# A change to a kernel

A Trainium2 kernel in raw Bass. Each change is traced through the code before it is run; then its result is given, and at the end why.

## The inputs

The reference program's inputs, by name, type and shape:

~~~text
x: float32 [8, 256, 128]
ctx_1024: float32 [8, 512, 128]
mask_1x1xSxS2_ff0: float32 [1, 1, 256, 512]
L0_xattn_Wq: float32 [128, 128]
L0_xattn_Wk: float32 [128, 128]
L0_xattn_Wv: float32 [128, 128]
L0_xattn_Wo: float32 [128, 128]
L0_ffn_gate_w: float32 [16, 128]
L0_ffn_bias_e: float32 [16]
L0_ffn_up_w: float32 [16, 64, 128]
L0_ffn_down_w: float32 [16, 128, 64]
L0_ffn_shared_up: float32 [256, 128]
L0_ffn_shared_down: float32 [128, 256]
L1_xattn_W: float32 [128, 256]
L1_xattn_b: float32 [128]
L1_ffn_w_router: float32 [128, 8]
L1_ffn_w_up: float32 [7, 128, 512]
L1_ffn_w_gate: float32 [7, 128, 512]
L1_ffn_w_down: float32 [7, 512, 128]
L1_ffn_ws_up: float32 [128, 512]
L1_ffn_ws_gate: float32 [128, 512]
L1_ffn_ws_down: float32 [512, 128]
L2_xattn_Wq: float32 [128, 128]
L2_xattn_bq: float32 [128]
L2_xattn_Aq: float32 [16, 128]
L2_xattn_Bq: float32 [128, 16]
L2_xattn_Wf: float32 [256, 128]
L2_xattn_bf: float32 [256]
L2_xattn_Af: float32 [16, 128]
L2_xattn_Bf: float32 [256, 16]
L2_xattn_Wp: float32 [128, 128]
L2_xattn_bp: float32 [128]
L2_xattn_Ap: float32 [16, 128]
L2_xattn_Bp: float32 [128, 16]
L2_ffn_gate: float32 [128, 8]
L2_ffn_experts_w1: float32 [8, 128, 512]
L2_ffn_experts_w2: float32 [8, 512, 128]
L2_ffn_experts_w3: float32 [8, 128, 512]
L3_xattn_Wq: float32 [128, 128]
L3_xattn_bq: float32 [128]
L3_xattn_Wk: float32 [128, 128]
L3_xattn_bk: float32 [128]
L3_xattn_Wv: float32 [128, 128]
L3_xattn_bv: float32 [128]
L3_xattn_Wo: float32 [128, 128]
L3_xattn_bo: float32 [128]
L3_ffn_expert_sel: float32 [64, 128]
L3_ffn_keys: float32 [64, 128, 128]
L3_ffn_values: float32 [64, 128, 128]
~~~

## The kernel

This version passes the check below. Parts that the changes do not touch are left out, as marked.

~~~python
from contextlib import ExitStack
import numpy as np
import concourse.bass as bass
from concourse import mybir
F32 = mybir.dt.float32
BF16 = mybir.dt.bfloat16
F16 = mybir.dt.float16
I32 = mybir.dt.int32
U32 = mybir.dt.uint32
ACT = mybir.ActivationFunctionType
ALU = mybir.AluOpType
AX = mybir.AxisListType
ds = bass.ds
P = 128
B = 8
TOK = 256
N = B * TOK
NT = N // P
TPB = TOK // P
# ... lines 20 to 22 left out
J = H // 2
# ... lines 24 to 50 left out
class Core:
    def __init__(self, nc, ctx):
# ... lines 53 to 60 left out
        self.ident_bf = self.sb("ident_bf", [P, P], BF16)
# ... lines 62 to 74 left out
        self.bank = [ctx.enter_context(nc.psum_tensor(f"bank{i}", [P, 512], F32)) for i in range(8)]
# ... lines 76 to 110 left out
def start_phase(c, arg):
    nc = c.nc
    loaded, const, moved = c.sem("x_loaded"), c.sem("const_ready"), c.sem("const_copied")
    with nc.Block() as block:
# ... lines 115 to 121 left out
        def _(pool):
            nc.gpsimd.memset(c.ident[:, :], 0.0).then_inc(const, 1)
            pool.wait_ge(const, 1)
            nc.gpsimd.affine_select(out=c.ident[:, :], in_=c.ident[:, :], compare_op=ALU.not_equal, fill=1.0,
                                    base=0, pattern=[[-1, P]], channel_multiplier=1).then_inc(const, 1)
        @block.vector
        def _(dve):
# ... lines 129 to 132 left out
            nc.vector.tensor_copy(c.ident_bf[:, :], c.ident[:, :]).then_inc(moved, 1)
# ... lines 134 to 190 left out
def attention_phase(c, layer, arg):
    nc = c.nc
    causal = layer == 2
    keys = 2 * P if causal else CTX
    kt_n = keys // P
    NA = NB = 1 if causal else 2
    SPAN = 384 if causal else 1024
    scale = float(D) ** -0.5
    tag = f"a{layer}_"
    with Phase(c, tag) as ph:
# ... lines 201 to 204 left out
        q_full = sb("q_full", [P, TOK], F32)
        k_part = sb("k_part", [P, PARTS, keys], BF16)
        q_part = sb("q_part", [P, PARTS, TOK], BF16)
        KS = sb("KS", [P, 2, J, keys], BF16)
        QS = sb("QS", [P, 2, J, TOK], BF16)
# ... lines 210 to 213 left out
        m_rows = sb("m_rows", [2 * PARTS * 4, 2, TOK], BF16)
        rsum = sb("rsum", [P, TPB, H], F32)
        oT = sb("oT", [P, 2, TOK], F32)
        attn = sb("attn", [P, TPB, P], F32)
        attnT = sb("attnT", [P, TOK], F32)
        k_dram = nc.dram_tensor(tag + "k_dram", [2, SLOTS, P, keys], BF16)
        q_dram = nc.dram_tensor(tag + "q_dram", [2, SLOTS, P, TOK], BF16)
        a_bank, b_bank, o_bank, misc, m_bank = c.bank[0:2], c.bank[2:4], c.bank[4:6], c.bank[6], c.bank[7]
        bfview = c.wb[:, :].bitcast(BF16)
        if causal:
# ... lines 224 to 237 left out
        LOADS = 16 * (5 if causal else 1)
        SETUP = 5 if causal else 7
# ... lines 240 to 254 left out
        parts_m, turned_m, rows_m = sem("parts_m"), sem("turned_m"), sem("rows_m")
# ... lines 256 to 261 left out
        def reach(eng, s, n):
            if n > 0:
                eng.wait_ge(s, n)
        def head(h):
            return h // 2, h % 2, 64 * (h % 2)
        def logits_slot(i, h):
            return (i, H - LAG + h) if h < LAG else (i + 1, h - LAG)
        LAG = 3
        GROUPS = H // 4
        WEIGH = 5 if causal else 4
# ... lines 272 to 274 left out
        with nc.Block() as block:
            @block.sync
            def _(sp):
# ... lines 278 to 291 left out
                def stack_in(b, g):
# ... lines 293 to 296 left out
                    for par in range(2):
                        rows = slice(64 * par, 64 * par + 64)
                        dst = slice(64 * par, 64 * par + QROWS)
                        for stack_of, dram in ((KS, k_dram), (QS, q_dram)):
                            slots_of = dram[p, :, rows, :].rearrange("s (d j) k -> s d j k", d=D)[:, :, 4 * g:4 * g + 4, :]
                            sp.dma_start(stack_of[dst, p, 4 * g:4 * g + 4, :], slots_of).then_inc(stack[p][g], 16)
                def aug_in(b, g):
                    p = b % 2
                    reach(sp, rows_m, 2 * b + g + 1)
# ... lines 306 to 308 left out
                if causal:
# ... lines 310 to 318 left out
                if not causal:
# ... lines 320 to 329 left out
                if not causal:
# ... lines 331 to 333 left out
                for i in range(B):
                    aug_in(i, 1)
                    if i + 3 < B:
                        reach(sp, proj_v, i + 2)
                        if not causal:
# ... lines 339 to 349 left out
            def _(pool):
# ... lines 351 to 382 left out
                if causal:
# ... lines 384 to 386 left out
                    nc.gpsimd.affine_select(out=diagonal, in_=diagonal, compare_op=ALU.is_ge, fill=-1e30,
                                            base=0, pattern=[[0, 2], [-1, P]], channel_multiplier=1).then_inc(setup_pool, 1)
                def cut(b, h):
                    reach(pool, exp_done, H * b + h + 1)
                    blocks = E[:, h % EBUFS, :].rearrange("k (n q) -> k n q", n=3)[:, 0::2, :]
                    nc.gpsimd.affine_select(out=blocks, in_=blocks, compare_op=ALU.is_ge, fill=0.0,
                                            base=0, pattern=[[0, 2], [1, P]], channel_multiplier=-1).then_inc(cut_done, 1)
                chain = Count(pool, pool_step)
                for b in range(2):
                    for op in split_k(chain, b) + split_q(chain, b):
                        op()
                    if b == 0 and not causal:
# ... lines 399 to 401 left out
                if causal:
                    cut(0, 0)
                for i in range(B):
# ... lines 405 to 407 left out
                    for h in range(1, H + 1):
                        if causal and h < H:
                            cut(i, h)
                        elif causal and i + 1 < B:
                            cut(i + 1, 0)
                        if h == LAG - 1:
# ... lines 414 to 417 left out
                        if h == LAG + 7 and i + 1 < B:
                            split_max(chain, i + 1, 0)
            @block.vector
            def _(dve):
# ... lines 422 to 424 left out
                nc.vector.memset(KS[:, :, :, :], 1.0).then_inc(rows_of_ones, 1)
                if causal:
# ... lines 427 to 451 left out
                def maximum(b, h):
# ... lines 453 to 457 left out
                    for t in range(TPB):
                        least = neg_max[:, g, t, col:col + 1]
                        if causal:
# ... lines 461 to 468 left out
                def keep_sums_at(b, it):
                    g = (it - WEIGH - kt_n) // 4
                    if not causal and (it - WEIGH - kt_n) % 4 == 0 and 0 <= g < GROUPS:
# ... lines 472 to 474 left out
                        nc.vector.tensor_copy(oT[:, G % 2, :], o_bank[G % 2][:, 0:TOK]).then_inc(kept_s, 1)
                def normalise(b, g):
                    G = GROUPS * b + g
                    reach(dve, turned_s, G + 1)
                    sums = o_bank[G % 2][:, TOK:2 * TOK].rearrange("q (t j c) -> q t j c", t=TPB, j=4)
# ... lines 480 to 489 left out
                def add_to_x(b):
                    reach(dve, out_o, b + 1)
                    xs = c.x[:, TPB * (b + 1):TPB * (b + 2), :]
                    nc.vector.tensor_tensor(xs, xs, misc[:, 0:TOK].rearrange("q (t d) -> q t d", t=TPB), ALU.add).then_inc(x_done, 1)
# ... lines 494 to 499 left out
                if not causal:
                    sum_ctx(0)
                    sum_ctx(1)
                for h in range(H - LAG + 1):
                    maximum(0, h)
                for i in range(B):
                    for h in range(1, H + 1):
# ... lines 507 to 513 left out
                        elif i + 1 < B:
                            maximum(i + 1, H - LAG)
                        if h == 9 and i > 0:
                            add_to_x(i - 1)
                        if h == 8 and i + 2 < B and not causal:
# ... lines 519 to 524 left out
            def _(act):
                def exps(b, h):
                    n = H * b + h
                    for u in range(NB):
# ... lines 529 to 531 left out
                        if causal:
# ... lines 533 to 535 left out
                def keep_k(b):
# ... lines 537 to 539 left out
                    bias = bias_qk[:, 1:2] if causal else 0.0
                    nc.scalar.activation(k_part[:, 0, :], misc[:, 0:keys], ACT.Identity, bias=bias)
                    nc.scalar.activation(k_full[:, :], misc[:, 0:keys], ACT.Identity, bias=bias).then_inc(full_k, 1)
                def keep_q(b):
# ... lines 544 to 546 left out
                    bias = bias_q[:, :] if causal else 0.0
                    nc.scalar.activation(q_part[:, 0, :], misc[:, 0:TOK], ACT.Identity, bias=bias, scale=scale)
                    nc.scalar.activation(q_full[:, :], misc[:, 0:TOK], ACT.Identity, bias=bias, scale=scale).then_inc(full_q, 1)
# ... lines 550 to 553 left out
                def keep_max(b, g):
                    reach(act, turned_m, 2 * b + g + 1)
                    reach(act, aug[(b - 1) % 2][g], 32 * ((b - 1) // 2 + 1))
                    nc.scalar.copy(m_rows[:, g, :], m_bank[:, :].bitcast(BF16)[0:2 * PARTS * 4, TOK * g:TOK * g + TOK]).then_inc(rows_m, 1)
                def keep_sums(b, g):
# ... lines 559 to 561 left out
                    nc.scalar.copy(oT[:, G % 2, :], o_bank[G % 2][:, 0:TOK]).then_inc(kept_s, 1)
                def keep_sums_at(b, it):
                    g = (it - WEIGH - kt_n) // 4
                    if causal and (it - WEIGH - kt_n) % 4 == 0 and 0 <= g < GROUPS:
                        keep_sums(b, g)
                def keep_o(b):
                    reach(act, turned_o, b + 1)
                    nc.scalar.copy(attnT[:, :], misc[:, 0:TOK]).then_inc(kept_o, 1)
                if causal:
# ... lines 571 to 580 left out
                for i in range(B):
                    for h in range(1, H + 1):
# ... lines 583 to 592 left out
                        if h == LAG + 1:
# ... lines 594 to 598 left out
                        if h == LAG + 9 and i + 1 < B:
                            keep_max(i + 1, 0)
                for it in range(H + 1, 2 * H):
                    keep_sums_at(B - 1, it)
                keep_o(B - 1)
            @block.tensor
            def _(pe):
                def project_k(b):
                    pe.wait_ge(ctx_in[b % 2], 16 * (b // 2 + 1))
                    nc.tensor.matmul(misc[:, 0:keys], w[:, 1, :], ctxT[:, b % 2, :], start=True, stop=True).then_inc(proj_k, 1)
                def project_q(b):
                    nc.tensor.matmul(misc[:, 0:TOK], w[:, 0, :], c.xnT[:, TOK * b:TOK * b + TOK], start=True, stop=True).then_inc(proj_q, 1)
                def project_v(b):
                    for t in range(kt_n):
                        out = misc[:, P * t:P * t + P]
                        last = nc.tensor.matmul(out, ctxT[:, b % 2, P * t:P * t + P], w[:, 2, :], start=True, stop=not causal)
                        if causal:
                            last = nc.tensor.matmul(out, c.ones[0:1, :], bias_row[0:1, 0, :], start=False, stop=True)
                    last.then_inc(proj_v, 1)
                def logits_qk(masked, b, h, t):
                    n = H * b + h
                    p = b % 2
                    j, _, row = head(h)
                    rows = slice(row, row + QROWS)
                    if causal:
                        reach(pe, max_done, 2 * n - 2)
                        for t in range(TPB):
                            out = a_bank[h % 2][:, P * t:P * t + P * (t + 1)]
                            last = nc.tensor.matmul(out, QS[rows, p, j, P * t:P * t + P], KS[rows, p, j, 0:P * (t + 1)], start=True, stop=True)
                        last.then_inc(logits_a, 1)
                        return
                    reach(pe, max_done, 2 * n + t - 1)
                    last = nc.tensor.matmul(a_bank[t][:, :], QS[rows, p, j, P * t:P * t + P], KS[rows, p, j, :], start=True, stop=True)
                    for m in range(PARTS if masked else 0):
                        last = nc.tensor.matmul(a_bank[t][:, :], c.ident_bf[:, :], mask_q[:, m, t, :], start=False, stop=True,
                                                skip_group_check=True)
                    last.then_inc(logits_a, 1)
                def logits_kq(masked, b, h, u):
                    n = NB * (H * b + h) + u
                    p = b % 2
                    j, _, row = head(h)
                    rows = slice(row, row + AUG)
                    reach(pe, exp_done, n - 1)
                    if causal:
                        out = b_bank[h % 2]
                        for t in range(TPB):
                            last = nc.tensor.matmul(out[:, 2 * P * t:2 * P + P * t], KS[rows, p, j, P * t:P * t + P], QS[rows, p, j, P * t:TOK],
                                                    start=True, stop=True)
                        last.then_inc(logits_b, 1)
                        return
                    for t in (2 * u, 2 * u + 1):
                        out = b_bank[u][:, TOK * (t % 2):TOK * (t % 2) + TOK]
                        last = nc.tensor.matmul(out, KS[rows, p, j, P * t:P * t + P], QS[rows, p, j, :], start=True, stop=True)
                        for m in range(PARTS if masked else 0):
                            last = nc.tensor.matmul(out, c.ident_bf[:, :], mask_k[:, m, t, :], start=False, stop=True,
                                                    skip_group_check=True)
                    last.then_inc(logits_b, 1)
                def weigh_v(b, g, k):
                    G = GROUPS * b + g
                    n = H * b + 4 * g + 4
                    if k == 0:
                        reach(pe, cut_done if causal else exp_done, n if causal else NB * n)
                        reach(pe, full_v, b + 1)
                        reach(pe, norm_done, G - 1)
                    for m in range(4):
                        h = 4 * g + m
                        first = P * k if causal else 0
                        at = 2 * P * k if causal else TOK * k
                        last = nc.tensor.matmul(o_bank[G % 2][32 * m:32 * m + PVC, first:TOK], V[:, b % 2, k, h, :],
                                                E[:, h % EBUFS, at:at + TOK - first], start=(k == 0), stop=(k == kt_n - 1))
                    if k == kt_n - 1:
                        last.then_inc(pv_done, 1)
                def turn_sums(b, g):
                    G = GROUPS * b + g
                    reach(pe, kept_s, G + 1)
                    for t in range(TPB):
                        last = nc.tensor.transpose(o_bank[G % 2][:, TOK + P * t:TOK + P * t + P], oT[:, G % 2, P * t:P * t + P], c.ident[:, :])
                    last.then_inc(turned_s, 1)
                def values_at(b, it):
                    for g in range(GROUPS):
                        k = it - WEIGH - 4 * g
                        if 0 <= k < kt_n:
# ... lines 681 to 686 stand in the diff
                    out = m_bank[:, :].bitcast(BF16)
                    for t in range(TPB):
                        last = nc.tensor.transpose(out[0:2 * PARTS * 4, TOK * g + P * t:TOK * g + P * t + P],
                                                   m_part[:, g, t, :, :, :].rearrange("q r m j -> q (r m j)"), c.ident_bf[:, :])
                    last.then_inc(turned_m, 1)
                def turn_o(b):
                    reach(pe, norm_done, GROUPS * (b + 1))
                    for t in range(TPB):
                        last = nc.tensor.transpose(misc[:, P * t:P * t + P], attn[:, t, :], c.ident[:, :])
                    last.then_inc(turned_o, 1)
                def project_o(b):
                    reach(pe, kept_o, b + 1)
                    for t in range(TPB):
                        out = misc[:, P * t:P * t + P]
                        last = nc.tensor.matmul(out, attnT[:, P * t:P * t + P], w[:, 3, :], start=True, stop=not causal)
                        if causal:
                            last = nc.tensor.matmul(out, c.ones[0:1, :], bias_row[0:1, 1, :], start=False, stop=True)
                    last.then_inc(out_o, 1)
                def heads_together(masked, b, h, ab, ah):
                    for u in range(2):
                        if u < NB and b is not None:
                            logits_kq(masked, b, h, u)
                        if u < NA and ab is not None:
                            logits_qk(masked, ab, ah, u)
                def program(masked):
                    if masked:
                        pe.wait_ge(mask_ready, 1)
                    pe.wait_ge(stack[0][0], 64)
                    for h in range(H - LAG):
                        if h == H // 2:
                            pe.wait_ge(stack[0][1], 64)
                        heads_together(masked, None, None, 0, h)
                        if h == 8:
                            turn_max(0, 0)
                    reach(pe, aug[0][0], 32)
                    heads_together(masked, 0, 0, 0, H - LAG)
                    for i in range(B):
                        for h in range(1, H + 1):
                            if h in (LAG, LAG + 8) and i + 1 < B:
                                pe.wait_ge(stack[(i + 1) % 2][(h - LAG) // 8], 64 * ((i + 1) // 2 + 1))
                            if h == 8:
                                reach(pe, aug[i % 2][1], 32 * (i // 2 + 1))
                            if h < H:
                                ab, ah = logits_slot(i, h)
                                heads_together(masked, i, h, ab if ab < B else None, ah)
                            elif i + 1 < B:
                                reach(pe, aug[(i + 1) % 2][0], 32 * ((i + 1) // 2 + 1))
# ... lines 734 to 739 stand in the diff
                                project_k(i + 2)
                            if h == 2 and i + 2 < B:
                                reach(pe, full_k, i + 3)
                                project_q(i + 2)
                            if h == LAG + 1:
                                turn_max(i, 1)
                            if h == 5 and i + 1 < B:
                                reach(pe, full_q, min(i + 3, B))
                                reach(pe, x_done, i - 1)
                                project_v(i + 1)
                            if h == 7 and i > 0:
                                reach(pe, full_v, min(i + 2, B))
                                turn_o(i - 1)
                            if h == 8 and i > 0:
                                project_o(i - 1)
                            if h == LAG + 9 and i + 1 < B:
                                turn_max(i + 1, 0)
                    for it in range(H + 1, 2 * H):
                        values_at(B - 1, it)
                    reach(pe, x_done, B - 1)
                    turn_o(B - 1)
                    project_o(B - 1)
                pe.wait_ge(loaded, LOADS)
                if causal:
                    for n, (a, b) in enumerate(((0, 0), (1, 1), (1, 2), (2, 3))):
                        last = nc.tensor.matmul(misc[:, P * n:P * n + P], lora_a[:, a, :], lora_b[:, b, :], start=True, stop=True)
                    last.then_inc(lora_done, 1)
                if causal:
                    pe.wait_ge(setup, SETUP)
                for b in range(2):
                    project_k(b)
                    reach(pe, full_k, b + 1)
                    project_q(b)
                    reach(pe, full_q, b + 1)
                project_v(0)
                pe.wait_ge(setup, SETUP)
                if causal:
                    program(False)
                else:
                    masked = pe.value_load(any_mask_i[0:1, 0:1], min_val=0, max_val=1)
                    with pe.If(masked > 0):
                        program(True)
                    with pe.Else():
                        program(False)
CHUNK = 512
NC = N // CHUNK
TPC = CHUNK // P
E0 = 16
HID0 = 8 + 2
def dense_block(c, ph, up, gate, down, weighted, router, hidden, first=0, chunks=NC):
    nc = c.nc
    tiles = len(up)
    order = list(range(weighted, tiles)) + list(range(weighted))
    RB = 3 if gate else 12
    r = ph.sb("relu", [P, RB, CHUNK], F32)
    prod = ph.sb("prod", [P, 2, CHUNK], F32)
    hT = hidden[:, 0:2 * tiles * CHUNK].rearrange("p (b i t) -> p b i t", b=2, i=tiles)
    up_bank, side_bank, down_bank = c.bank[0:2], c.bank[2:4], c.bank[4:6]
    sides = tiles if gate else weighted
    up_done, side_done, act_done, prod_done, h_done = (ph.sem(n) for n in ("up_done", "side_done", "act_done", "prod_done", "h_done"))
    down_done, x_done = ph.sem("down_done"), ph.sem("x_done")
    if gate:
        h_done = prod_done
    DOWN_AT = 1 if gate else 4
    X_AT = 3 if gate else 7
    def side_number(q, k):
        if gate:
            return tiles * q + k
        return None if order[k] >= weighted else weighted * q + k - (tiles - weighted)
    with nc.Block() as block:
        @block.sync
        def _(sp):
            router.loads(sp)
        @block.tensor
        def _(pe):
            def up_product(q, k):
                n, i = tiles * q + k, order[k]
                need(pe, act_done if not gate else prod_done, n - 1)
                rhs = c.xnT[:, CHUNK * (first + q):CHUNK * (first + q + 1)]
                nc.tensor.matmul(up_bank[n % 2][:, :], up[i], rhs, start=True, stop=True).then_inc(up_done, 1)
# ... lines 820 to 912 left out
class Router0:
# ... lines 914 to 947 left out
    def pe_weights(self, pe):
        nc, c = self.c.nc, self.c
        pe.wait_ge(self.ready, 1)
        for t in range(NT):
            out = c.bank[6 + t // 8][:, :].bitcast(BF16)[0:PARTS * E0, P * (t % 8):P * (t % 8) + P]
            last = nc.tensor.transpose(out, self.part[:, t, :, :].rearrange("p m e -> p (m e)"), c.ident_bf[:, :])
# ... lines 954 to 995 left out
        before = c.const[:, BEFORE_AT:BEFORE_AT + 16].rearrange("p (g h) -> p g h", g=4).unsqueeze(1).to_broadcast([P, NT, 4, 4])
# ... lines 997 to 1089 left out
def layer3_attention(c, arg):
    nc = c.nc
    KT = CTX // P
    with Phase(c, "a3_") as ph:
# ... lines 1094 to 1099 left out
        qT = sb("qT", [P, 2, TOK], F32)
# ... lines 1101 to 1106 left out
        probT = sb("probT", [P, KT, TOK], F32)
        headT = sb("headT", [P, TOK], F32)
# ... lines 1109 to 1126 left out
        with nc.Block() as block:
# ... lines 1128 to 1138 left out
            def _(pe):
                def project(b, p, g):
# ... lines 1141 to 1144 left out
                    nc.tensor.matmul(q_bank[:, 0:TOK], w[:, 0, :], c.xnT[:, ds(TOK * b, TOK)], start=True, stop=True).then_inc(proj_q, 1)
# ... lines 1146 to 1162 left out
                def weigh(b, p, g):
# ... lines 1164 to 1166 left out
                    for k in range(KT):
                        last = nc.tensor.matmul(o_bank[:, 0:TOK], v[:, p, k, :], probT[:, k, :], start=(k == 0), stop=(k == KT - 1))
                    last.then_inc(head_out, 1)
                def project_out(b, p, g):
                    pe.wait_ge(head_kept, b + 1)
                    for t in range(TPB):
                        last = nc.tensor.matmul(o_bank[:, TOK + P * t:TOK + P * t + P], headT[:, P * t:P * t + P], w[:, 3, :],
# ... lines 1174 to 1188 left out
            def _(act):
                def project(b, p, g):
# ... lines 1191 to 1194 left out
                    nc.scalar.activation(qT[:, p, :], q_bank[:, 0:TOK], ACT.Identity, bias=bias_q[:, :], scale=scale).then_inc(full_q, 1)
# ... lines 1196 to 1202 left out
                def step(b, p, g):
# ... lines 1204 to 1208 left out
                    nc.scalar.copy(headT[:, :], o_bank[:, 0:TOK]).then_inc(head_kept, 1)
# ... lines 1210 to 1218 left out
            def _(dve):
# ... lines 1220 to 1228 left out
                def step(b, p, g):
# ... lines 1230 to 1241 left out
                    for t in range(TPB):
                        xs = c.x[:, ds(TPB * b + TPB + t, 1), :].rearrange("p o d -> p (o d)")
                        last = nc.vector.scalar_tensor_tensor(out=xs, in0=o_bank[:, TOK + P * t:TOK + P * t + P], scalar=inverse[:, p, t:t + 1],
# ... lines 1245 to 1265 left out
        self.before = {1: 0, 2: NT, 3: 3 * NT}[layer]
# ... lines 1267 to 1745 left out
def kernel(**inputs):
# ... lines 1747 to 1751 left out
    out = nc.dram_tensor("out", (B, TOK, P), F32, kind="ExternalOutput").ap()
# ... lines 1753 to 1755 left out
~~~

## The check

Each version is built for the chip and then run in the instruction-level simulator with its race detector on. The run must end, and the outputs must be finite and agree with the reference within bounds. A version can fail by a data race, a semaphore race, a deadlock, NaN or inf, wrong values, a read of memory that it has not written, or a refusal by the build. The simulator fills memory that was never written with NaN and refuses most reads of bytes that still belong to an earlier tile.

## Change 1, to the kernel above

~~~diff
--- before.py
+++ after.py
@@ -681,6 +681,11 @@
                             weigh_v(b, g, k)
                         if it == 4 * g + TURN:
                             turn_sums(b, g)
+                def fill(i, h):
+                    if causal and h % 4 in (3, 0) and not (h in (3, 4) and i == 0):
+                        reach(pe, rows_m, 2 * i + 1 + (1 if h > LAG + 1 else 0))
+                        for _ in range(2):
+                            nc.tensor.matmul(m_bank[:, TOK:2 * TOK], c.ident_bf[:, :], KS[:, i % 2, 0, :], start=True, stop=True)
                 def turn_max(b, g):
                     reach(pe, parts_m, 2 * b + g + 1)
                     reach(pe, rows_m, 2 * (b - 1) + g + 1)
@@ -734,6 +739,7 @@
                                 heads_together(masked, i + 1, 0, i + 1, H - LAG)
                             for b, it in slots(i, h):
                                 values_at(b, it)
+                            fill(i, h)
                             if h == 1 and i + 2 < B:
                                 reach(pe, x_done, i - 1)
                                 reach(pe, full_v, i + 1)
~~~

### Trace

1. Hunk one adds `fill(i, h)`: when causal and h is 3, 4, 7, 8, 11, 12, 15 or 16 (less h 3 and 4 at i = 0), it waits on `rows_m`, then issues two matmuls into `m_bank[:, TOK:2 * TOK]` (bank 7, fp32 columns 256..511) from `c.ident_bf` and `KS[:, i % 2, 0, :]`. Hunk two calls `fill(i, h)` after `values_at` in each trip and before that trip's `turn_max`.

2. Operands. `c.ident_bf` is [128, 128] BF16 and `KS[:, p, 0, :]` is [128, 256] BF16 because `keys = 2 * P`. The output is [128, 256] F32, half of one 2 KiB bank. All are legal for the tensor engine. The whole of KS is set by `nc.vector.memset(KS[:, :, :, :], 1.0)`, so rows that no DMA fills are finite and written. `ident_bf` comes from `start_phase`.

3. Do fill's bytes meet the maxima? `turn_max` writes `out[0:2 * PARTS * 4, TOK * g + P * t: ...]` in the BF16 view: BF16 columns 0..511, which are fp32 columns 0..255. Fill writes 256..511. `start=True` clears written-bits for the bank, but the transposes overwrite and never accumulate, as the Trainium skill's PSUM page says of 2-byte transposes. The values stay intact.

4. Can fill write bank 7 while the scalar engine reads it in `keep_max`? The PSUM page makes this a collision even at disjoint columns. `turn_max(i, 1)` is at h = 4 and `turn_max(i + 1, 0)` at h = 12, both after fill. At h = 3 and 4, 2i+1 turns have been issued and the wait is 2i+1. At h = 7, 8, 11 and 12, 2i+2 have been issued and the wait is 2i+2. At h = 15 and 16, 2i+3 have been issued but the wait is still 2i+2, one short.

5. Does anything else close h = 15? `heads_together(masked, i, 15, ...)` runs first, and its `logits_kq` has `reach(pe, exp_done, n - 1)` with n = 16i+15, so 16i+14 exps are finished, through exps(i, 13). `keep_max(i + 1, 0)` sits at ACT trip `h == LAG + 9`, trip 12. The scalar queue is strict FIFO, so that read ended before exps(i, 13) signalled, provided that exp is in trip 13 or later; its call is in left-out lines. At i = 7 no turn for batch 8 exists, and 16 is the final `rows_m` count. No cycle appears, because each awaited row belongs to a turn already issued.

6. Who writes `KS[:, i % 2, 0, :]` later? `stack_in(b, g)` does `sp.dma_start(stack_of[dst, p, 4 * g:4 * g + 4, :], slots_of)`. With b = i+2, g = 0 it writes the same p, j = 0..3, in rows 0..QROWS-1 and 64.. of all 256 keys. In the unchanged program, j = 0 serves heads 0 and 1, and the whole g = 0 group serves heads 0..7, so the last reader of that group is `logits_kq(i, 7)` at trip h = 7.

7. Can that DMA overlap fill? Take i = 0: `project_k(2)` is issued at h = 1 and `project_q(2)` at h = 2. Batch 2's stack must be ready by h = LAG = 3 of trip i = 1, where `pe.wait_ge(stack[(i + 1) % 2][...], 64 * ...)` stands. Fill reads `KS[:, 0, 0, :]` at h = 7, 8, 11, 12, 15 and 16 of i = 0. Fill increments nothing. A later PE semaphore could cover it by queue order, but the batch's last logits signal, `logits_b` for (0, 15), is issued before fill(0, 15) and fill(0, 16).

8. The releasing waits of `stack_in` are in left-out lines. A release by heads 0..7 leaves the fills from h = 7 or 8 onward open; a release by the last head of the batch still leaves the two latest trips open. Only a signal issued after fill(0, 16) and before h = 3 of the next batch would cover all of them, and no printed line ties the stack to one. The same holds for i = 1..5.

9. The PSUM side closes through the exp chain, and shapes and initial data close too. The open place is the tensor engine's late read of KS, j = 0, against the refill DMA two batches ahead, an SBUF access pair with no printed order. Outputs would be unaffected, since fill's result is unread, so a report of a data race is the expected failure.

Verdict before the run: it fails with a data race (chance of passing: 24 in 100).

### Result

The version failed with a data race.

~~~text
RaceCondition: Single-core race (core 0)
WRITE(a2_KS) without proper synchronization with prior op READ(a2_KS) which is PE instruction #2333, but this WRITE is only synchronized with PE instructions through #2299. The current op is SDMA packets on HWDGE queue of SP (qSPDynamicHW) engines 0,1,2,3,4,5 (#283 on engine 0).
Prior Instruction I-14536 :  PE Matmult out=[dt.float32@bank7_set+256:[[512, 128], [1, 256]]] in=[dt.bfloat16@a2_KS_set:[[4096, 128], [1, 256]], dt.bfloat16@ident_bf_set:[[128, 128], [1, 128]]] start_tensor_calc=True stop_tensor_calc=True tile_size=(128, 128) tile_position=(0, 0) 
Current Instruction I-12294 :  SP DMACopy wait:S[a2_logits_b]>=8 out=[dt.bfloat16@a2_KS_set:[[4096, 48], [1, 1], [1, 1024]]] in=[dt.bfloat16@a2_k_dram_set:[[32768, 6], [2048, 8], [1, 1024]]] queue=qSPDynamicHW mode=Copy oob_is_err=True cce_op=AluOpType.bypass single_packet=False ant_dge_precooked=False  update:S[a2_stack00]+=16
~~~

## Trying a fix

Step 8 found this. The SP write to `a2_KS` waits for `a2_logits_b` >= 8, head (0, 7)'s signal, covering PE through #2299; fill's read is #2333. The repair needs a moving operand that no DMA refills; `c.ident_bf`, unlike a new release, leaves the refill's timing alone.

~~~diff
--- before.py
+++ after.py
@@ -685,6 +685,6 @@
                     if causal and h % 4 in (3, 0) and not (h in (3, 4) and i == 0):
                         reach(pe, rows_m, 2 * i + 1 + (1 if h > LAG + 1 else 0))
-                        for _ in range(2):
-                            nc.tensor.matmul(m_bank[:, TOK:2 * TOK], c.ident_bf[:, :], KS[:, i % 2, 0, :], start=True, stop=True)
+                        for _ in range(4):
+                            nc.tensor.matmul(m_bank[:, TOK:TOK + P], c.ident_bf[:, :], c.ident_bf[:, :], start=True, stop=True)
                 def turn_max(b, g):
                     reach(pe, parts_m, 2 * b + g + 1)
~~~

`c.ident_bf` is written in `start_phase` and only read here, so no refill can meet the fills. Four matmuls of 128 columns stream the same 512 columns as before, inside columns 256 to 383 of bank 7, and no semaphore count changes. The remaining risk is the fill at h = 15, whose `rows_m` wait is one short and which rests on left-out exp calls, likely in order. That risk, hidden until now, seems small. Chance of passing: 88 in 100.

The patched version passed the check.

The run confirms that with `c.ident_bf` as moving operand the race is gone and nothing else fails the check; it was not run on a chip. The patch cures the fault and adds no order. It gives up half of each output's width and doubles the matmul count. An alternative is a refill wait on a signal issued after the fills, with `aug_in(i + 1, 0)` moved ahead of `stack_in(i + 2, 0)` on SP, since PE waits for it before the fill at h = 16. The forecast's exp order at h = 15 is, as it says, a guess at left-out lines; h = 16 has the same short wait for i below 7.

## Why change 1 failed

A counter releases a buffer only for readers ordered before the increments it counts. Before the change, the last reader of a group of heads was `logits_kq`, whose own matmul carries `logits_b`, so the count covered it. From h = 7 on, `fill` reads after the signal that releases its group, and it sends none.

By the code, only the checker objects: `keep_max` reads fp32 columns 0..255, and nothing in `attention_phase` reads 256..511 of bank 7, so a torn read would be discarded.

The trace in hindsight. The trace's forecast of a data race was right, by the true cause; steps 6 to 8 decided it and hold. Step 8 rested on left-out lines for the release; the message settles it as the step's first case, which leaves every i = 0 fill from h = 7 open. Step 5 rested on the left-out trip of exps(i, 13). The patched version keeps that same bank 7 wait and passes, so the check reported no fault there.

To carry over. When a read of a refilled buffer is added, such as a filler matmul that signals nothing, check each operand against the DMA that refills its buffer: a wait whose counted increments were all issued before the read does not hold the refill back for it, so something else must order the two, such as a wait on a signal issued after the read.
